# SchNet interaction block: gathered messages, scatter-add, residual softplus and layer normalisation

A Trainium2 kernel in raw Bass, and a series of changes to it. Each change is traced through the code, then its result is given.

`prepare` loads the tables, computes `h` as `x` times `w_in` plus a bias, builds index rows in bf16 halves, zeroes four `agg` replicas and sets a flag that says whether every group's `dst` values fit a window of 128 nodes. `edges` walks quads of 512 edges: the tensor engine makes the filter and merges edges with equal source inside each 128-edge tile, the scalar engine runs the softplus chain and stages the sums, the vector engine builds masks, targets and messages, and gpsimd scatters each tile into its own replica with an accumulating DMA. `finish` adds the replicas, applies the output weight and softplus, adds `x` and normalises each row. Semaphores order all of it: in `edges` and `finish` most start with `CREDIT` = 4, and `after(k)` = k + 5 is the count reached once quad k is done, so waits on `after(k - 2)` or `after(k - 4)` guard buffers of two or four slots.

## The kernel

This version passes the check below.

~~~python
from contextlib import ExitStack
import concourse.bass as bass
from concourse import mybir
ALU = mybir.AluOpType
ACT = mybir.ActivationFunctionType
AX_X = mybir.AxisListType.X
F32 = mybir.dt.float32
BF16 = mybir.dt.bfloat16
I32 = mybir.dt.int32
P = 128
QUAD = 4
QE = QUAD * P
GROUP = 2
GT = GROUP * QUAD
GE = GROUP * QE
REPLICAS = QUAD
EPS = 1e-5
C_SRC, C_WEIGHT, C_DUMMY, C_NODE = 0, GT, 2 * GT, 3 * GT
COLS = 3 * GT + 1
CREDIT = 4
HS = 5
def after(k):
    return k + CREDIT + 1
def quad_of(i, j):
    return i * (2 * GROUP) + j
def group_of(i, j):
    return i * 2 + j // GROUP
def prepare(nc, t):
    A_, S = t["dram"], t["sbuf"]
    cols_all, dst_all, ident, tri = S["cols_all"], S["dst_all"], S["ident"], S["tri"]
    nodes_pad, tiles, groups = t["nodes_pad"], t["tiles"], t["groups"]
    blocks = -(-groups // P)
    hi_mask = (-(-t["nodes"] // P) * P - 1)
    hi_mask = (1 << hi_mask.bit_length()) - P
    nq = nodes_pad // QE
    passes = nq // HS
    NA = A_["w_fT"].shape[0]
    assert nq % HS == 0 and hi_mask < (1 << 15)
    with ExitStack() as ctx:
        def sb(name, shape, dt):
            return ctx.enter_context(nc.sbuf_tensor(f"{name}_sb", shape, dt))
        def sem(name):
            return ctx.enter_context(nc.semaphore(f"{name}_sem"))
        nat = sb("nat", [P, 2, tiles], I32)
        hi_int = sb("hi_int", [P, tiles], I32)
        hi_row = sb("hi_row", [P, 2, tiles], BF16)
        lo_row = sb("lo_row", [P, 2, tiles], BF16)
        src_col = sb("src_col", [P, tiles], I32)
        w_col = sb("w_col", [P, tiles], F32)
        dst_g = sb("dst_g", [P, blocks, GE], I32)
        least = sb("least", [P, blocks], F32)
        most = sb("most", [P, blocks], F32)
        span = sb("span", [P, blocks], F32)
        wide = sb("wide", [P, blocks], F32)
        wide_any = sb("wide_any", [P, 1], F32)
        base_int = sb("base_int", [P, blocks], I32)
        base_bc = sb("base_bc", [P, groups], I32)
        part_i = sb("part_i", [P, 1], I32)
        part = sb("part", [P, 1], F32)
        dummy = sb("dummy_row", [P, 1], F32)
        ones_col = sb("ones_col", [P, 1], F32)
        ones_sq = sb("ones_sq", [P, P], F32)
        zeros = sb("zeros", [P, nodes_pad // 8], F32)
        xT = sb("xT", [P, HS, QE], F32)
        h_sb = sb("h_sb", [P, HS, QE], F32)
        w_in = sb("w_in", [P, P], F32)
        b_in = sb("b_in", [P, P], F32)
        h_ps = ctx.enter_context(nc.psum_tensor("h_ps", [P, HS, QE], F32))
        flag_ps = ctx.enter_context(nc.psum_tensor("flag_ps", [P, QE], F32))
        dstg_in, nat_in, dnat_in = sem("dstg_in"), sem("nat_in"), sem("dnat_in")
        col_in, w_in_sem, wts_in, tab_in = sem("col_in"), sem("w_in_sem"), sem("wts_in"), sem("tab_in")
        xT_in = [sem(f"xT_in{s}") for s in range(HS)]
        h_out = [sem(f"h_out{s}") for s in range(HS)]
        rows_out, base_out, base_in, basebc_in = (sem("rows_out"), sem("base_out"), sem("base_in"),
                                                  sem("basebc_in"))
        zeroed, zeros_set, part_set, dummy_set = sem("zeroed"), sem("zeros_set"), sem("part_set"), sem("dummy_set")
        consts_set, lims_set, lims_done, span_done = (sem("consts_set"), sem("lims_set"), sem("lims_done"),
                                                      sem("span_done"))
        base_done, flag_mm, flag_done, hi_masked = sem("base_done"), sem("flag_mm"), sem("flag_done"), sem("hi_masked")
        hi_done, lo_done, cols_set, h_mm, h_done = (sem("hi_done"), sem("lo_done"), sem("cols_set"), sem("h_mm"),
                                                    sem("h_done"))
        iota_done, attr_ones, sel_zero, sel_set = (sem("iota_done"), sem("attr_ones"), sem("sel_zero"),
                                                   sem("sel_set"))
        wf_zero, wf_in = sem("wf_zero"), sem("wf_in")
        masks_base, masks_done, weights_set = sem("masks_base"), sem("masks_done"), sem("weights_set")
        block = ctx.enter_context(nc.Block())
        @block.sync
        def _(sp):
            for b in range(blocks):
                n = min(P, groups - b * P)
                sp.dma_start(dst_g[0:n, b, :], A_["dst_g"][b * P:b * P + n]).then_inc(dstg_in, 16)
            sp.dma_start(w_in[:], A_["w_inT"]).then_inc(wts_in, 16)
            sp.dma_start(b_in[:], A_["b_in"]).then_inc(wts_in, 16)
            sp.dma_start(nat[:, 0, :], A_["src_nat"]).then_inc(nat_in, 16)
            sp.dma_start(nat[:, 1, :], A_["dst_nat"]).then_inc(dnat_in, 16)
            sp.dma_start(src_col[:], A_["src_col"]).then_inc(col_in, 16)
            sp.dma_start(w_col[:], A_["w_col"]).then_inc(w_in_sem, 16)
            sp.dma_start(dst_all[:], A_["dst_col"]).then_inc(tab_in, 16)
            sp.wait_ge(wf_zero, 1)
            for q in range(QUAD):
                sl = slice(q * P, (q + 1) * P)
                sp.dma_start(S["w_f"][q * NA:(q + 1) * NA, sl], A_["w_fT"]).then_inc(wf_in, 16)
                sp.dma_start(S["w_f"][QUAD * NA:QUAD * NA + 1, sl], A_["b_f"]).then_inc(wf_in, 16)
            sp.dma_start(S["w_out"][:], A_["w_outT"]).then_inc(tab_in, 16)
            sp.dma_start(S["b_out"][:], A_["b_out"]).then_inc(tab_in, 16)
            def load_x(i, s, again):
                if again:
                    sp.wait_ge(h_mm, i * HS + (s + 1 - HS))
                sp.dma_start(xT[:, s, :], A_["xT"][:, bass.ds(i * (HS * QE) + s * QE, QE)]).then_inc(xT_in[s], 16)
            for s in range(HS):
                load_x(0, s, False)
            sp.wait_ge(base_done, 1)
            for b in range(blocks):
                n = min(P, groups - b * P)
                sp.dma_start(A_["bases"][b * P:b * P + n], base_int[0:n, b:b + 1]).then_inc(base_out, 16)
            with sp.Fori(1, passes) as i:
                for s in range(HS):
                    load_x(i, s, True)
            sp.wait_ge(base_out, 16 * blocks)
            bases_row = A_["bases"].rearrange("g a -> a g")
            sp.dma_start(S["base_row"][:], bases_row[:, 0:groups]).then_inc(base_in, 16)
            sp.dma_start(base_bc[:], bases_row[:, 0:groups].broadcast_to([P, groups])).then_inc(basebc_in, 16)
            sp.wait_ge(hi_done, 2)
            sp.wait_ge(lo_done, 2)
            for a in range(2):
                for r, half in ((2 * a, hi_row), (2 * a + 1, lo_row)):
                    sp.dma_start(A_["rows"][r].rearrange("(p c) -> p c", p=P), half[:, a, :]).then_inc(rows_out, 16)
            sp.wait_ge(rows_out, 64)
            sp.wait_ge(base_in, 16)
            sp.wait_ge(tab_in, 48)
            sp.wait_ge(wf_in, 32 * QUAD)
        @block.gpsimd
        def _(pool):
            nc.gpsimd.memset(zeros[:], 0.0).then_inc(zeros_set, 1)
            nc.gpsimd.iota(part_i[:], pattern=[[0, 1]], base=0, channel_multiplier=1).then_inc(iota_done, 1)
            nc.gpsimd.memset(ones_sq[:], 1.0).then_inc(masks_base, 1)
            pool.wait_ge(zeros_set, 1)
            step = nodes_pad // 8
            for q in range(8):
                for r in range(REPLICAS):
                    flat = A_["agg"][r].rearrange("(p a) f -> p (a f)", p=P)
                    n = nodes_pad // 8
                    pool.dma_start(flat[:, q * n:(q + 1) * n], zeros[:]).then_inc(zeroed, 16)
            pool.wait_ge(masks_base, 1)
            nc.gpsimd.affine_select(out=tri[:], in_=ones_sq[:], compare_op=ALU.is_ge, fill=0.0, base=0,
                                    pattern=[[-1, P]], channel_multiplier=1).then_inc(masks_done, 1)
            nc.gpsimd.affine_select(out=ident[:], in_=ones_sq[:], compare_op=ALU.is_equal, fill=0.0, base=0,
                                    pattern=[[-1, P]], channel_multiplier=1).then_inc(masks_done, 1)
            pool.wait_ge(w_in_sem, 16)
            nc.gpsimd.tensor_copy(cols_all[:, :, C_WEIGHT:C_WEIGHT + GT],
                                  w_col[:].rearrange("p (g t) -> p g t", t=GT)).then_inc(weights_set, 1)
            pool.wait_ge(weights_set, 1)
            pool.wait_ge(masks_done, 2)
            pool.wait_ge(zeroed, 16 * 8 * REPLICAS)
        @block.scalar
        def _(act):
            def store_h(i, s):
                act.wait_ge(h_done, i * HS + (s + 1))
                rows = A_["h"][bass.ds(i * (HS * QE) + s * QE, QE)].rearrange("(p t) f -> p (t f)", t=QUAD)
                act.dma_start(rows, h_sb[:, s, :]).then_inc(h_out[s], 16)
            with act.Fori(0, passes) as i:
                for s in range(HS):
                    store_h(i, s)
            for a in range(2):
                act.wait_ge(hi_masked, a + 1)
                nc.scalar.copy(hi_row[:, a, :], hi_int[:]).then_inc(hi_done, 1)
            for s in range(HS):
                act.wait_ge(h_out[s], 16 * passes)
        @block.tensor
        def _(pe):
            pe.wait_ge(wts_in, 32)
            def products(i, s, again):
                pe.wait_ge(xT_in[s], i * 16 + 16)
                if again:
                    pe.wait_ge(h_done, i * HS + (s + 1 - HS))
                x_s = xT[:, s, :].rearrange("k (p t) -> k p t", t=QUAD)
                for q in range(QUAD):
                    mm = nc.tensor.matmul(h_ps[:, s, q * P:(q + 1) * P], x_s[:, :, q], w_in[:], start=True, stop=True)
                mm.then_inc(h_mm, 1)
            for s in range(HS):
                products(0, s, False)
            with pe.Fori(1, passes) as i:
                for s in range(HS):
                    products(i, s, True)
            pe.wait_ge(span_done, 3)
            nc.tensor.matmul(flag_ps[0:1, 0:1], wide_any[:], ones_col[:], start=True, stop=True).then_inc(flag_mm, 1)
        @block.vector
        def _(dve):
            nc.vector.memset(S["w_f"][:], 0.0).then_inc(wf_zero, 1)
            nc.vector.memset(least[:], 0.0).then_inc(lims_set, 1)
            nc.vector.memset(most[:], 0.0).then_inc(lims_set, 1)
            nc.vector.memset(ones_col[:], 1.0)
            nc.vector.memset(S["ones_row"][:], 1.0)
            nc.vector.memset(S["half"][:], 0.5)
            nc.vector.memset(S["minus_half"][:], -0.5)
            nc.vector.memset(S["attr"][:], 1.0)
            nc.vector.memset(S["sel_src"][:], 0.0).then_inc(sel_zero, 1)
            nc.vector.memset(S["sel_dst"][:], 1.0).then_inc(sel_zero, 1)
            dve.wait_ge(sel_zero, 2)
            nc.vector.memset(S["sel_src"][0:2, :], 1.0)
            nc.vector.memset(S["sel_dst"][0:2, :], 0.0).then_inc(sel_set, 1)
            dve.wait_ge(dstg_in, 16 * blocks)
            dve.wait_ge(lims_set, 2)
            for b in range(blocks):
                n = min(P, groups - b * P)
                nc.vector.tensor_reduce(least[0:n, b:b + 1], dst_g[0:n, b, :], AX_X, ALU.min).then_inc(lims_done, 1)
                nc.vector.tensor_reduce(most[0:n, b:b + 1], dst_g[0:n, b, :], AX_X, ALU.max).then_inc(lims_done, 1)
            dve.wait_ge(lims_done, 2 * blocks)
            nc.vector.tensor_copy(base_int[:], least[:]).then_inc(base_done, 1)
            nc.vector.tensor_tensor(span[:], most[:], least[:], ALU.subtract).then_inc(span_done, 1)
            dve.wait_ge(span_done, 1)
            nc.vector.tensor_scalar(wide[:], span[:], float(P - 1), None, ALU.is_gt).then_inc(span_done, 1)
            dve.wait_ge(span_done, 2)
            nc.vector.tensor_reduce(wide_any[:], wide[:], AX_X, ALU.add).then_inc(span_done, 1)
            def split(a, arrived):
                dve.wait_ge(arrived, 16)
                if a:
                    dve.wait_ge(hi_done, a)
                nc.vector.tensor_scalar(hi_int[:], nat[:, a, :], hi_mask, None, ALU.bitwise_and).then_inc(hi_masked, 1)
                dve.wait_ge(hi_masked, a + 1)
                nc.vector.tensor_tensor(lo_row[:, a, :], nat[:, a, :], hi_int[:], ALU.subtract).then_inc(lo_done, 1)
            def add_bias(i, s, again):
                dve.wait_ge(h_mm, i * HS + (s + 1))
                if again:
                    dve.wait_ge(h_out[s], i * 16)
                nc.vector.tensor_tensor(h_sb[:, s, :].rearrange("p (t f) -> p t f", t=QUAD),
                                        h_ps[:, s, :].rearrange("p (t f) -> p t f", t=QUAD),
                                        b_in[:].rearrange("p (a f) -> p a f", a=1).broadcast_to([P, QUAD, P]),
                                        ALU.add).then_inc(h_done, 1)
            dve.wait_ge(wts_in, 32)
            for s in range(HS):
                add_bias(0, s, False)
            with dve.Fori(1, passes) as i:
                for s in range(HS):
                    add_bias(i, s, True)
            split(0, nat_in)
            dve.wait_ge(iota_done, 1)
            nc.vector.tensor_copy(part[:], part_i[:]).then_inc(part_set, 1)
            dve.wait_ge(part_set, 1)
            nc.vector.tensor_scalar(dummy[:], part[:], float(t["nodes"]), None, ALU.add).then_inc(dummy_set, 1)
            dve.wait_ge(col_in, 16)
            nc.vector.tensor_copy(cols_all[:, :, C_SRC:C_SRC + GT],
                                  src_col[:].rearrange("p (g t) -> p g t", t=GT)).then_inc(cols_set, 1)
            dve.wait_ge(dummy_set, 1)
            nc.vector.tensor_scalar(cols_all[:, :, C_DUMMY:C_DUMMY + GT],
                                    src_col[:].rearrange("p (g t) -> p g t", t=GT), -1.0, dummy[:, 0:1],
                                    ALU.mult, ALU.add).then_inc(cols_set, 1)
            split(1, dnat_in)
            dve.wait_ge(flag_mm, 1)
            nc.vector.tensor_copy(S["flag"][:], flag_ps[0:1, 0:1]).then_inc(flag_done, 1)
            dve.wait_ge(basebc_in, 16)
            nc.vector.tensor_scalar(cols_all[:, :, C_NODE], base_bc[:], part[:, 0:1], None,
                                    ALU.add).then_inc(cols_set, 1)
            dve.wait_ge(cols_set, 3)
            dve.wait_ge(flag_done, 1)
            dve.wait_ge(sel_set, 1)
def edges(nc, t):
    A_, S = t["dram"], t["sbuf"]
    cols_all, dst_all, ident, tri = S["cols_all"], S["dst_all"], S["ident"], S["tri"]
    groups = t["groups"]
    quads = groups * GROUP
    passes = (groups - 1) // 2
    rest = quads - 4 * passes
    with ExitStack() as ctx:
        def sb(name, shape, dt):
            return ctx.enter_context(nc.sbuf_tensor(f"{name}_sb", shape, dt))
        def psum(name, shape):
            return ctx.enter_context(nc.psum_tensor(name, shape, F32))
        def sem(name):
            return ctx.enter_context(nc.semaphore(f"{name}_sem"))
        attr = S["attr"]
        KA = attr.shape[0]
        rows = sb("rows", [4, 2, GE], BF16)
        window = sb("window", [P, 2, P], F32)
        cols = sb("cols", [P, 2, COLS], F32)
        dst_i = sb("dst_i", [P, 2, GT], I32)
        onehot = sb("onehot", [P, 2, QE], F32)
        merge = sb("merge", [P, 2, QE], F32)
        count = sb("count", [P, 2, QUAD], F32)
        moved = sb("moved", [P, 2, QUAD], F32)
        target = sb("target", [P, 4, QUAD], I32)
        size = sb("size", [P, 2, QE], F32)
        expo = sb("expo", [P, 2, QE], F32)
        logp = sb("logp", [P, 2, QE], F32)
        filt = sb("filt", [P, QE], F32)
        gath = sb("gath", [P, 2, QE], F32)
        msg = sb("msg", [P, 2, QE], F32)
        stage = sb("stage", [P, 4, QE], F32)
        src_ps = psum("src_ps", [P, QE])
        dst_ps = psum("dst_ps", [P, QE])
        filt_ps = psum("filt_ps", [P, 2, QE])
        gath_ps = psum("gath_ps", [P, 2, QE])
        sum_ps = psum("sum_ps", [P, 2, QE])
        loads_in = [sem(f"loads_in{s}") for s in range(2)]
        gathered = [sem(f"gathered{s}") for s in range(2)]
        scattered = [sem(f"scattered{r}") for r in range(REPLICAS)]
        spread_done = sem("spread_done")
        onehot_done = sem("onehot_done")
        merge_done = sem("merge_done")
        target_done = sem("target_done")
        gather_done = sem("gather_done")
        linear_done = sem("linear_done")
        size_done, exp_done, log_done = sem("size_done"), sem("exp_done"), sem("log_done")
        filt_done = sem("filt_done")
        msg_done = sem("msg_done")
        sum_done = sem("sum_done")
        stage_done = sem("stage_done")
        landed = sem("landed")
        rows_asked = sem("rows_asked")
        moved_done = sem("moved_done")
        cols_done = sem("cols_done")
        block = ctx.enter_context(nc.Block())
        def both_ways(eng, body):
            wide = eng.value_load(S["flag"][0:1, 0:1], min_val=0, max_val=groups)
            with eng.If(wide == 0):
                body(True)
            with eng.Else():
                body(False)
        def steps(eng, step, local, head=()):
            for j in head:
                step(0, j, local)
            with eng.Fori(0, passes) as i:
                for j in range(4):
                    step(i, j, local)
            for j in range(rest):
                step(passes, j, local, last=True)
        def beyond(j, last):
            return last and j >= rest
        @block.sync
        def _(sp):
            def load(i, g, local):
                s = g % 2
                group = i * 2 + g
                sp.wait_ge(linear_done, after((group - 2) * GROUP + 1))
                sp.wait_ge(spread_done, after((group - 2) * GROUP + 1))
                sp.dma_start(attr[0:KA - 1, s, :], A_["attrT"][:, bass.ds(group * (GROUP * P), GROUP * P)]
                             ).then_inc(loads_in[s], 16)
                sp.dma_start(rows[:, s, :], A_["rows"][:, bass.ds(group * GE, GE)]).then_inc(loads_in[s], 16)
                if local:
                    sp.wait_ge(gather_done, after((group - 2) * GROUP + 1))
                    base = sp.value_load(S["base_row"][0:1, bass.ds(group, 1)], min_val=0, max_val=t["nodes"] - 1)
                    sp.dma_start(window[:, s, :], A_["h"][bass.ds(base, P)]).then_inc(loads_in[s], 16)
            def body(local):
                with sp.Fori(0, passes) as i:
                    for g in range(2):
                        load(i, g, local)
                for g in range(rest // GROUP):
                    load(passes, g, local)
            both_ways(sp, body)
        def loads(local):
            return 48 if local else 32
        @block.tensor
        def _(pe):
            for s in (spread_done, gather_done, linear_done, sum_done):
                pe.sem_inc(s, CREDIT)
            def arrived(i, j, local):
                pe.wait_ge(loads_in[(j // GROUP) % 2], (i + (j // GROUP) // 2 + 1) * loads(local))
            def spread(i, j, local):
                k, g, e = quad_of(i, j), (j // GROUP) % 2, (j % GROUP) * QE
                arrived(i, j, local)
                pe.wait_ge(merge_done, after(k - 1))
                nc.tensor.matmul(src_ps[:], S["sel_src"][:], rows[:, g, e:e + QE], start=True, stop=True)
                if local:
                    pe.wait_ge(onehot_done, after(k - 1))
                mm = nc.tensor.matmul(dst_ps[:], S["sel_dst"][:], rows[:, g, e:e + QE], start=True, stop=True)
                mm.then_inc(spread_done, 1)
            def linear(i, j, local):
                k, g, e = quad_of(i, j), (j // GROUP) % 2, (j % GROUP) * P
                arrived(i, j, local)
                pe.wait_ge(filt_done, after(k - 2))
                mm = nc.tensor.matmul(filt_ps[:, j % 2, :], attr[:, g, e:e + P], S["w_f"][:], start=True, stop=True)
                mm.then_inc(linear_done, 1)
            def gather(i, j, local):
                k, g = quad_of(i, j), (j // GROUP) % 2
                pe.wait_ge(onehot_done, after(k))
                pe.wait_ge(msg_done, after(k - 2))
                for q in range(QUAD):
                    mm = nc.tensor.matmul(gath_ps[:, j % 2, q * P:(q + 1) * P], onehot[:, j % 2, q * P:(q + 1) * P],
                                          window[:, g, :], start=True, stop=True)
                mm.then_inc(gather_done, 1)
            def merge_sources(i, j):
                k = quad_of(i, j)
                pe.wait_ge(merge_done, after(k))
                pe.wait_ge(msg_done, after(k))
                pe.wait_ge(stage_done, after(k - 2))
                for q in range(QUAD):
                    sl = slice(q * P, (q + 1) * P)
                    mm = nc.tensor.matmul(sum_ps[:, j % 2, sl], merge[:, j % 2, sl], msg[:, j % 2, sl],
                                          start=True, stop=True)
                mm.then_inc(sum_done, 1)
            def step(i, j, local, last=False):
                if local and not beyond(j + 1, last):
                    gather(i, j + 1, local)
                if not beyond(j + 2, last):
                    spread(i, j + 2, local)
                    linear(i, j + 2, local)
                if j >= 0:
                    merge_sources(i, j)
            def body(local):
                spread(0, 0, local)
                linear(0, 0, local)
                steps(pe, step, local, head=(-1,))
            both_ways(pe, body)
        @block.vector
        def _(dve):
            for s in (onehot_done, merge_done, target_done, filt_done, msg_done, moved_done, cols_done):
                dve.sem_inc(s, CREDIT)
            def begin(i, j, local):
                k, s, g, c = quad_of(i, j), j % 2, (j // GROUP) % 2, (j % GROUP) * QUAD
                group = group_of(i, j)
                if j % GROUP == 0:
                    dve.wait_ge(msg_done, after(k - 3))
                    if not local:
                        nc.vector.tensor_copy(dst_i[:, g, :], dst_all[:, bass.ds(group * GT, GT)])
                    nc.vector.tensor_copy(cols[:, g, :], cols_all[:, bass.ds(group, 1), :].rearrange("p a c -> p (a c)")
                                          ).then_inc(cols_done, 1)
                dve.wait_ge(cols_done, after(group))
                dve.wait_ge(spread_done, after(k))
                if local:
                    dve.wait_ge(gather_done, after(k - 2))
                    nc.vector.tensor_scalar(onehot[:, s, :], dst_ps[:], cols[:, g, C_NODE:C_NODE + 1], None,
                                            ALU.is_equal).then_inc(onehot_done, 1)
                dve.wait_ge(sum_done, after(k - 2))
                for q in range(QUAD):
                    sl = slice(q * P, (q + 1) * P)
                    ins = nc.vector.scalar_tensor_tensor(out=merge[:, s, sl], in0=src_ps[:, sl],
                                                         scalar=cols[:, g, C_SRC + c + q:C_SRC + c + q + 1],
                                                         in1=tri[:], op0=ALU.is_equal, op1=ALU.mult,
                                                         accum_out=count[:, s, q:q + 1])
                ins.then_inc(merge_done, 1)
            def targets_a(i, j):
                k, s, g, c = quad_of(i, j), j % 2, (j // GROUP) % 2, (j % GROUP) * QUAD
                dve.wait_ge(merge_done, after(k))
                nc.vector.scalar_tensor_tensor(out=moved[:, s, :], in0=count[:, s, :], scalar=1.5,
                                               in1=cols[:, g, C_DUMMY + c:C_DUMMY + c + QUAD],
                                               op0=ALU.is_gt, op1=ALU.mult).then_inc(moved_done, 1)
            def targets_b(i, j):
                k, s, g, c = quad_of(i, j), j % 2, (j // GROUP) % 2, (j % GROUP) * QUAD
                dve.wait_ge(moved_done, after(k))
                dve.wait_ge(landed, after(k - 4) * QUAD)
                nc.vector.tensor_tensor(target[:, j % 4, :], moved[:, s, :], cols[:, g, C_SRC + c:C_SRC + c + QUAD],
                                        ALU.add).then_inc(target_done, 1)
            def softplus(i, j):
                k, s = quad_of(i, j), j % 2
                dve.wait_ge(log_done, after(k))
                dve.wait_ge(msg_done, after(k - 1))
                nc.vector.scalar_tensor_tensor(out=filt[:], in0=filt_ps[:, s, :], scalar=0.0, in1=logp[:, s, :],
                                               op0=ALU.max, op1=ALU.add).then_inc(filt_done, 1)
            def messages(i, j, local):
                k, s, g, c = quad_of(i, j), j % 2, (j // GROUP) % 2, (j % GROUP) * QUAD
                dve.wait_ge(filt_done, after(k))
                if local:
                    dve.wait_ge(gather_done, after(k))
                else:
                    dve.wait_ge(gathered[s], (i * 2 + j // 2 + 1) * (16 * QUAD))
                dve.wait_ge(sum_done, after(k - 2))
                rows_of_h = gath_ps if local else gath
                for q in range(QUAD):
                    sl = slice(q * P, (q + 1) * P)
                    ins = nc.vector.scalar_tensor_tensor(out=msg[:, s, sl], in0=filt[:, sl],
                                                         scalar=cols[:, g, C_WEIGHT + c + q:C_WEIGHT + c + q + 1],
                                                         in1=rows_of_h[:, s, sl], op0=ALU.mult, op1=ALU.mult)
                ins.then_inc(msg_done, 1)
            def step(i, j, local, last=False):
                more = not beyond(j + 1, last)
                if more:
                    begin(i, j + 1, local)
                if j >= 0:
                    softplus(i, j)
                if more:
                    targets_a(i, j + 1)
                if j >= 0:
                    messages(i, j, local)
                if more:
                    targets_b(i, j + 1)
            both_ways(dve, lambda local: steps(dve, step, local, head=(-1,)))
        @block.scalar
        def _(act):
            for s in (size_done, exp_done, log_done, stage_done):
                act.sem_inc(s, CREDIT)
            def chain(i, j):
                k, s = quad_of(i, j), j % 2
                act.wait_ge(linear_done, after(k))
                act.wait_ge(exp_done, after(k - 2))
                nc.scalar.activation(size[:, s, :], filt_ps[:, s, :], ACT.Abs).then_inc(size_done, 1)
                act.wait_ge(size_done, after(k))
                act.wait_ge(log_done, after(k - 2))
                nc.scalar.activation(expo[:, s, :], size[:, s, :], ACT.Exp, scale=-1.0).then_inc(exp_done, 1)
                act.wait_ge(exp_done, after(k))
                act.wait_ge(filt_done, after(k - 2))
                nc.scalar.activation(logp[:, s, :], expo[:, s, :], ACT.Ln, bias=S["half"][:, 0:1],
                                     scale=0.5).then_inc(log_done, 1)
            def stage_sums(i, j):
                k = quad_of(i, j)
                act.wait_ge(sum_done, after(k))
                act.wait_ge(landed, after(k - 4) * QUAD)
                nc.scalar.copy(stage[:, j % 4, :], sum_ps[:, j % 2, :]).then_inc(stage_done, 1)
            def step(i, j, local, last=False):
                if not beyond(j + 1, last):
                    chain(i, j + 1)
                if j >= 0:
                    stage_sums(i, j)
            nc.scalar.preload_act_table_set("natural_log_exp_and_others")
            both_ways(act, lambda local: steps(act, step, local, head=(-1,)))
        @block.gpsimd
        def _(pool):
            pool.sem_inc(landed, CREDIT * QUAD)
            def gather_rows(i, j):
                k, s, g, c = quad_of(i, j), j % 2, (j // GROUP) % 2, (j % GROUP) * QUAD
                pool.wait_ge(cols_done, after(group_of(i, j)))
                pool.wait_ge(msg_done, after(k - 2))
                pool.sem_inc(rows_asked, 1)
                for q in range(QUAD):
                    nc.gpsimd.indirect_dma_start(
                        gath[:, s, q * P:(q + 1) * P], None, A_["h"],
                        bass.IndirectOffsetOnAxis(ap=dst_i[:, g, c + q:c + q + 1], axis=0)).then_inc(gathered[s], 16)
            def add(i, j, first):
                k = quad_of(i, j)
                pool.wait_ge(target_done, after(k))
                pool.wait_ge(stage_done, after(k))
                for q in range(QUAD):
                    if not first:
                        pool.wait_ge(scattered[q], k * 16)
                        pool.sem_inc(landed, 1)
                    nc.gpsimd.indirect_dma_start(
                        A_["agg"][q], bass.IndirectOffsetOnAxis(ap=target[:, j % 4, q:q + 1], axis=0),
                        stage[:, j % 4, q * P:(q + 1) * P], None, compute_op=ALU.add).then_inc(scattered[q], 16)
            def step(i, j, local, last=False, first=False):
                if not local and not beyond(j + 1, last):
                    gather_rows(i, j + 1)
                add(i, j, first)
            def body(local):
                if not local:
                    gather_rows(0, 0)
                for j in range(4):
                    step(0, j, local, first=(j == 0))
                with pool.Fori(1, passes) as i:
                    for j in range(4):
                        step(i, j, local)
                for j in range(rest):
                    step(passes, j, local, last=True)
                for q in range(REPLICAS):
                    pool.wait_ge(scattered[q], 16 * quads)
            both_ways(pool, body)
def finish(nc, t):
    A_, S = t["dram"], t["sbuf"]
    ident = S["ident"]
    nodes = t["nodes"]
    nq = -(-nodes // QE)
    passes = (nq - 2) // 4
    rest = nq - 4 * passes
    tail = nodes - (nq - 1) * QE
    assert tail % QUAD == 0
    NIN = REPLICAS + 1
    with ExitStack() as ctx:
        def sb(name, shape, dt=F32):
            return ctx.enter_context(nc.sbuf_tensor(f"{name}_sb", shape, dt))
        def psum(name, shape):
            return ctx.enter_context(nc.psum_tensor(name, shape, F32))
        def sem(name):
            return ctx.enter_context(nc.semaphore(f"{name}_sem"))
        part_sum = sb("part_sum", [P, 4, REPLICAS, QE])
        x_in = sb("x_in", [P, 4, QE])
        pair_a = sb("pair_a", [P, 2, QE])
        pair_b = sb("pair_b", [P, 2, QE])
        aggT = sb("aggT", [P, 2, QE])
        size = sb("n_size", [P, 2, QE])
        expo = sb("n_expo", [P, 2, QE])
        logp = sb("n_logp", [P, 2, QE])
        soft = sb("soft", [P, QE])
        res = sb("res", [P, QE])
        stats = sb("stats", [P, QUAD, 6])
        moments = sb("moments", [P, 2, QUAD, 2])
        rstd = sb("rstd", [P, 2, QUAD])
        varep = sb("varep", [P, 2, QUAD])
        normed = sb("normed", [P, 4, QE])
        aggT_ps = psum("aggT_ps", [P, 2, QE])
        out_ps = psum("out_ps", [P, 2, QE])
        parts_in = [sem(f"parts_in{s}") for s in range(4)]
        stored = [sem(f"stored{s}") for s in range(4)]
        pair_a_done, pair_b_done = sem("pair_a_done"), sem("pair_b_done")
        turned, turned_sb, linear_done = sem("turned"), sem("turned_sb"), sem("n_linear_done")
        size_done, exp_done, log_done = sem("n_size_done"), sem("n_exp_done"), sem("n_log_done")
        soft_done, res_done, stats_done, moments_done = (sem("soft_done"), sem("res_done"), sem("stats_done"),
                                                         sem("moments_done"))
        varep_done, rstd_done, norm_done = sem("varep_done"), sem("rstd_done"), sem("norm_done")
        block = ctx.enter_context(nc.Block())
        def steps(eng, step, head=()):
            for j in head:
                step(0, j)
            with eng.Fori(0, passes) as i:
                for j in range(4):
                    step(i, j)
            for j in range(rest):
                step(passes, j, last=True)
        def beyond(j, last):
            return last and j >= rest
        @block.sync
        def _(sp):
            def step(i, j, last=False):
                k, s = quad_of(i, j), j % 4
                n = tail // QUAD if last and j == rest - 1 else P
                at = bass.ds(k * QE, n * QUAD)
                sp.wait_ge(pair_a_done, after(k - 4))
                sp.wait_ge(pair_b_done, after(k - 4))
                for r in range(REPLICAS):
                    sp.dma_start(part_sum[:, s, r, :], A_["agg"][r][bass.ds(k * QE, QE)].rearrange(
                        "(p t) f -> p (t f)", t=QUAD)).then_inc(parts_in[s], 16)
                sp.wait_ge(res_done, after(k - 4))
                sp.dma_start(x_in[0:n, s, :], A_["x"][at].rearrange("(p t) f -> p (t f)", t=QUAD)
                             ).then_inc(parts_in[s], 16)
            steps(sp, step)
        @block.gpsimd
        def _(pool):
            for s in (pair_b_done, rstd_done):
                pool.sem_inc(s, CREDIT)
            def add_pair(i, j):
                k, s = quad_of(i, j), j % 4
                pool.wait_ge(parts_in[s], (i + j // 4 + 1) * (16 * NIN))
                pool.wait_ge(turned, after(k - 2))
                nc.gpsimd.tensor_tensor(pair_b[:, j % 2, :], part_sum[:, s, 2, :], part_sum[:, s, 3, :],
                                        ALU.add).then_inc(pair_b_done, 1)
            def step(i, j, last=False):
                if not beyond(j + 2, last):
                    add_pair(i, j + 2)
                k = quad_of(i, j)
                pool.wait_ge(varep_done, after(k))
                nc.gpsimd.tensor_tensor(rstd[:, j % 2, :], varep[:, j % 2, :], S["minus_half"][:],
                                        ALU.pow).then_inc(rstd_done, 1)
            add_pair(0, 0)
            add_pair(0, 1)
            steps(pool, step)
        @block.tensor
        def _(pe):
            for s in (turned, linear_done):
                pe.sem_inc(s, CREDIT)
            def turn(i, j):
                k, s = quad_of(i, j), j % 2
                pe.wait_ge(pair_a_done, after(k))
                pe.wait_ge(pair_b_done, after(k))
                pe.wait_ge(turned_sb, after(k - 2))
                for q in range(QUAD):
                    sl = slice(q * P, (q + 1) * P)
                    nc.tensor.matmul(aggT_ps[:, s, sl], pair_a[:, s, sl], ident[:], start=True, stop=False)
                    mm = nc.tensor.matmul(aggT_ps[:, s, sl], pair_b[:, s, sl], ident[:], start=False, stop=True)
                mm.then_inc(turned, 1)
            def linear(i, j):
                k, s = quad_of(i, j), j % 2
                pe.wait_ge(turned_sb, after(k))
                pe.wait_ge(soft_done, after(k - 2))
                for q in range(QUAD):
                    sl = slice(q * P, (q + 1) * P)
                    nc.tensor.matmul(out_ps[:, s, sl], aggT[:, s, sl], S["w_out"][:], start=True, stop=False)
                    mm = nc.tensor.matmul(out_ps[:, s, sl], S["ones_row"][:], S["b_out"][:], start=False, stop=True)
                mm.then_inc(linear_done, 1)
            def step(i, j, last=False):
                if not beyond(j + 1, last):
                    turn(i, j + 1)
                if j >= 0:
                    linear(i, j)
            steps(pe, step, head=(-1,))
        @block.scalar
        def _(act):
            nc.scalar.preload_act_table_set("natural_log_exp_and_others")
            for s in (turned_sb, size_done, exp_done, log_done):
                act.sem_inc(s, CREDIT)
            def copy_turned(i, j):
                k, s = quad_of(i, j), j % 2
                act.wait_ge(turned, after(k))
                act.wait_ge(linear_done, after(k - 2))
                nc.scalar.copy(aggT[:, s, :], aggT_ps[:, s, :]).then_inc(turned_sb, 1)
            def chain(i, j):
                k, s = quad_of(i, j), j % 2
                act.wait_ge(linear_done, after(k))
                act.wait_ge(exp_done, after(k - 2))
                nc.scalar.activation(size[:, s, :], out_ps[:, s, :], ACT.Abs).then_inc(size_done, 1)
                act.wait_ge(size_done, after(k))
                act.wait_ge(log_done, after(k - 2))
                nc.scalar.activation(expo[:, s, :], size[:, s, :], ACT.Exp, scale=-1.0).then_inc(exp_done, 1)
                act.wait_ge(exp_done, after(k))
                act.wait_ge(soft_done, after(k - 2))
                nc.scalar.activation(logp[:, s, :], expo[:, s, :], ACT.Ln, bias=S["half"][:, 0:1],
                                     scale=0.5).then_inc(log_done, 1)
            def store(i, j, last=False):
                k, s = quad_of(i, j), j % 4
                n = tail // QUAD if last and j == rest - 1 else P
                act.wait_ge(norm_done, after(k))
                act.dma_start(A_["out"][bass.ds(k * QE, n * QUAD)].rearrange("(p t) f -> p (t f)", t=QUAD),
                              normed[0:n, s, :]).then_inc(stored[s], 16)
            def step(i, j, last=False):
                if not beyond(j + 1, last):
                    copy_turned(i, j + 1)
                if j >= 0:
                    chain(i, j)
                    store(i, j, last)
            steps(act, step, head=(-1,))
            for s in range(4):
                act.wait_ge(stored[s], 16 * -(-(nq - s) // 4))
        @block.vector
        def _(dve):
            for s in (pair_a_done, soft_done, res_done, stats_done, moments_done, varep_done, norm_done):
                dve.sem_inc(s, CREDIT)
            def add_pair(i, j):
                k, s = quad_of(i, j), j % 4
                dve.wait_ge(parts_in[s], (i + j // 4 + 1) * (16 * NIN))
                dve.wait_ge(turned, after(k - 2))
                nc.vector.tensor_tensor(pair_a[:, j % 2, :], part_sum[:, s, 0, :], part_sum[:, s, 1, :],
                                        ALU.add).then_inc(pair_a_done, 1)
            def normalise(i, j, again, add_next):
                k, s = quad_of(i, j), j % 2
                dve.wait_ge(log_done, after(k))
                dve.wait_ge(res_done, after(k - 1))
                nc.vector.scalar_tensor_tensor(out=soft[:], in0=out_ps[:, s, :], scalar=0.0, in1=logp[:, s, :],
                                               op0=ALU.max, op1=ALU.add).then_inc(soft_done, 1)
                dve.wait_ge(soft_done, after(k))
                dve.wait_ge(norm_done, after(k - 1))
                nc.vector.tensor_tensor(res[:], soft[:], x_in[:, j % 4, :], ALU.add).then_inc(res_done, 1)
                dve.wait_ge(res_done, after(k))
                for q in range(QUAD):
                    ins = nc.vector.bn_stats(stats[:, q, :], res[:, q * P:(q + 1) * P])
                ins.then_inc(stats_done, 1)
                dve.wait_ge(stats_done, after(k))
                if add_next:
                    add_pair(i, j + 2)
                for q in range(QUAD):
                    ins = nc.vector.bn_aggr(moments[:, s, q, :], stats[:, q, :])
                ins.then_inc(moments_done, 1)
                dve.wait_ge(moments_done, after(k))
                nc.vector.tensor_scalar(varep[:, s, :], moments[:, s, :, 1], EPS, None, ALU.add).then_inc(varep_done, 1)
                dve.wait_ge(rstd_done, after(k))
                if again:
                    dve.wait_ge(stored[j % 4], (i + j // 4) * 16)
                for q in range(QUAD):
                    sl = slice(q * P, (q + 1) * P)
                    ins = nc.vector.tensor_scalar(normed[:, j % 4, sl], res[:, sl], moments[:, s, q, 0:1],
                                                  rstd[:, s, q:q + 1], ALU.subtract, ALU.mult)
                ins.then_inc(norm_done, 1)
            def step(i, j, last=False, again=True):
                normalise(i, j, again, add_next=not beyond(j + 2, last))
            add_pair(0, 0)
            add_pair(0, 1)
            for j in range(4):
                step(0, j, again=False)
            with dve.Fori(1, passes) as i:
                for j in range(4):
                    step(i, j)
            for j in range(rest):
                step(passes, j, last=True)
def schnet_block(nc, xT, x, dst_g, src_nat, dst_nat, src_col, dst_col, w_col, attrT, w_inT, b_in, w_fT, b_f, w_outT,
                 b_out, out):
    nodes = x.shape[0]
    groups = dst_g.shape[0]
    edges_pad = groups * GE
    nodes_pad = xT.shape[1]
    KA = QUAD * w_fT.shape[0] + 1
    assert nodes_pad >= nodes + P
    with ExitStack() as ctx:
        def sb(name, shape, dt=F32):
            return ctx.enter_context(nc.sbuf_tensor(f"{name}_sb", shape, dt))
        dram = dict(xT=xT, x=x, dst_g=dst_g, src_nat=src_nat, dst_nat=dst_nat, src_col=src_col, dst_col=dst_col,
                    w_col=w_col, attrT=attrT, w_inT=w_inT, b_in=b_in, w_fT=w_fT, b_f=b_f, w_outT=w_outT, b_out=b_out, out=out)
        dram["h"] = nc.dram_tensor("h", (nodes_pad, P), F32, kind="Internal").ap()
        dram["rows"] = nc.dram_tensor("index_rows", (4, edges_pad), BF16, kind="Internal").ap()
        dram["bases"] = nc.dram_tensor("bases", (-(-groups // P) * P, 1), I32, kind="Internal").ap()
        dram["agg"] = [nc.dram_tensor(f"agg{r}", (nodes_pad, P), F32, kind="Internal").ap() for r in range(REPLICAS)]
        sbuf = dict(
            cols_all=sb("cols_all", [P, groups, COLS]),
            dst_all=sb("dst_all", [P, groups * GT], I32),
            attr=sb("attr", [KA, 2, GROUP * P]),
            ident=sb("ident", [P, P]),
            tri=sb("tri", [P, P]),
            w_f=sb("w_f", [KA, QE]),
            w_out=sb("w_out", [P, P]),
            b_out=sb("b_out", [1, P]),
            ones_row=sb("ones_row", [1, P]),
            half=sb("half", [P, 1]),
            minus_half=sb("minus_half", [P, QUAD]),
            sel_src=sb("sel_src", [4, P], BF16),
            sel_dst=sb("sel_dst", [4, P], BF16),
            base_row=sb("base_row", [1, groups], I32),
            flag=sb("flag", [1, 1], I32),
        )
        t = dict(dram=dram, sbuf=sbuf, nodes=nodes, nodes_pad=nodes_pad, groups=groups, tiles=groups * GT)
        prepare(nc, t)
        edges(nc, t)
        finish(nc, t)
def layouts(x, src, dst, edge_attr_20, edge_weight, L0_gnn_W_in, L0_gnn_b_in, L0_gnn_W_f, L0_gnn_b_f, L0_gnn_W_out,
            L0_gnn_b_out):
    import numpy as np
    nodes, E = x.shape[0], src.shape[0]
    groups = -(-E // GE)
    pad = groups * GE - E
    nodes_pad = -(-(nodes + P) // (HS * QE)) * (HS * QE)
    src = np.pad(np.asarray(src), (0, pad), mode="edge")
    dst = np.pad(np.asarray(dst), (0, pad), mode="edge")
    w = np.pad(np.asarray(edge_weight), (0, pad))
    attr = np.pad(np.asarray(edge_attr_20), ((0, pad), (0, 0)))
    c = np.ascontiguousarray
    return {
        "xT": c(np.pad(np.asarray(x), ((0, nodes_pad - nodes), (0, 0))).T),
        "x": c(x),
        "dst_g": c(dst.reshape(groups, GE)),
        "src_nat": c(src.reshape(P, -1)),
        "dst_nat": c(dst.reshape(P, -1)),
        "src_col": c(src.reshape(-1, P).T),
        "dst_col": c(dst.reshape(-1, P).T),
        "w_col": c(w.reshape(-1, P).T),
        "attrT": c(attr.reshape(groups * GROUP, QUAD, P, -1).transpose(1, 3, 0, 2).reshape(-1, groups * GROUP * P)),
        "w_inT": c(np.asarray(L0_gnn_W_in).T),
        "b_in": c(np.tile(np.asarray(L0_gnn_b_in)[None, :], (P, 1))),
        "w_fT": c(np.asarray(L0_gnn_W_f).T),
        "b_f": c(np.asarray(L0_gnn_b_f)[None, :]),
        "w_outT": c(np.asarray(L0_gnn_W_out).T),
        "b_out": c(np.asarray(L0_gnn_b_out)[None, :]),
    }
def kernel(**inputs):
    import concourse.bacc as _bacc
    from concourse.bass_utils import run_bass_kernel_spmd as _run
    nc = _bacc.Bacc("TRN2", target_bir_lowering=False, num_devices=1)
    arrays = {f"in_{n}": a for n, a in layouts(**inputs).items()}
    args = [nc.dram_tensor(n, a.shape, mybir.dt.from_np(a.dtype), kind="ExternalInput").ap() for n, a in arrays.items()]
    out = nc.dram_tensor("out", inputs["x"].shape, F32, kind="ExternalOutput").ap()
    schnet_block(nc, *args, out)
    return _run(nc, [arrays], core_ids=[0]).results[0]["out"]
~~~

## The check

Each version is built for the chip and then run in the instruction-level simulator with its race detector on. The run must end, and the outputs must be finite and agree with the reference within bounds. A version can fail by a data race (a PSUM bank conflict among them), a semaphore race, a deadlock, NaN or inf, wrong values, a read of memory that it has not written, or a refusal by the build. The simulator fills memory that was never written with NaN and refuses most reads of bytes that still belong to an earlier tile.

## Change 1, to the kernel above

~~~diff
--- before.py
+++ after.py
@@ -186,7 +186,6 @@
             nc.tensor.matmul(flag_ps[0:1, 0:1], wide_any[:], ones_col[:], start=True, stop=True).then_inc(flag_mm, 1)
         @block.vector
         def _(dve):
-            nc.vector.memset(S["w_f"][:], 0.0).then_inc(wf_zero, 1)
             nc.vector.memset(least[:], 0.0).then_inc(lims_set, 1)
             nc.vector.memset(most[:], 0.0).then_inc(lims_set, 1)
             nc.vector.memset(ones_col[:], 1.0)
~~~

The change removes the vector engine's memset of `w_f` to zero in `prepare`, together with the increment of `wf_zero` attached to it. Two things are to be checked: whether every element of `w_f` that the matmul in `linear` reads has been written, and whether `sp.wait_ge(wf_zero, 1)` has an increment that satisfies it.

Two kinds of load write `w_f`: for each `q`, rows `q * NA` to `(q + 1) * NA` in the 128 columns `sl`, and row `QUAD * NA` in the same columns. `linear` reads all of `S["w_f"][:]`, shaped `[KA, QE]` with `KA` equal to 4 * `NA` + 1. Each of the first 4 * `NA` rows therefore has 128 written columns and 384 that nothing writes, which the simulator holds as NaN. That is a fault, but `linear` stands in `edges`, and `prepare` has to end first.

The only increment of `wf_zero` was on the removed memset, so it stays 0 while `sp.wait_ge(wf_zero, 1)` asks for 1. Sync stops there, ahead of `load_x(0, s, False)`, and `xT_in[0]` stays 0. `wts_in` does reach 32, because its loads precede the wait; the tensor engine then asks 16 of `xT_in[0]` and stops.

So `h_mm` stays 0 and the vector engine stops in `add_bias`, asking for 1. `h_done` stays 0 and the scalar engine stops in `store_h`, asking for 1. No queue holds an increment of `wf_zero`: `prepare` deadlocks before `w_f` is ever read.

Verdict: it deadlocks.

Result: the version deadlocked.

~~~text
DeadlockException: Deadlock detected!
simulate(): machine quiescent with 45 timeline(s) still parked — deadlock:
  core 0 I-264: parked on DeviceAcquire { device: Engine { engine: PE, component: WAIT_STAGE }, role: OTHER, parts: DeviceParts { mask: 65535, mode: 0 } }
  core 0 I-264: parked on SemWait { wait: SyncWait { sync_type: semaphore, id: 107, ant_name: Some("xT_in0_sem"), wait_mode: sem_ge_imm, wait_value: Some(16), wait_reg: None }, receive_overhead_ns: 29 }
  core 0 I-265: parked on DeviceAcquire { device: Engine { engine: PE, component: WAIT_STAGE }, role: OTHER, parts: DeviceParts { mask: 65535, mode: 0 } }
  core 0 I-266: parked on DeviceAcquire { device: Engine { engine: PE, component: WAIT_STAGE }, role: OTHER, parts: DeviceParts { mask: 65535, mode: 0 } }
[cut]
~~~

## Change 2, to the kernel above

~~~diff
--- before.py
+++ after.py
@@ -34,7 +34,6 @@
     hi_mask = (1 << hi_mask.bit_length()) - P
     nq = nodes_pad // QE
     passes = nq // HS
-    NA = A_["w_fT"].shape[0]
     assert nq % HS == 0 and hi_mask < (1 << 15)
     with ExitStack() as ctx:
         def sb(name, shape, dt):
@@ -96,11 +95,7 @@
             sp.dma_start(src_col[:], A_["src_col"]).then_inc(col_in, 16)
             sp.dma_start(w_col[:], A_["w_col"]).then_inc(w_in_sem, 16)
             sp.dma_start(dst_all[:], A_["dst_col"]).then_inc(tab_in, 16)
-            sp.wait_ge(wf_zero, 1)
-            for q in range(QUAD):
-                sl = slice(q * P, (q + 1) * P)
-                sp.dma_start(S["w_f"][q * NA:(q + 1) * NA, sl], A_["w_fT"]).then_inc(wf_in, 16)
-                sp.dma_start(S["w_f"][QUAD * NA:QUAD * NA + 1, sl], A_["b_f"]).then_inc(wf_in, 16)
+            sp.dma_start(S["w_f"][:], A_["w_fT"]).then_inc(tab_in, 16)
             sp.dma_start(S["w_out"][:], A_["w_outT"]).then_inc(tab_in, 16)
             sp.dma_start(S["b_out"][:], A_["b_out"]).then_inc(tab_in, 16)
             def load_x(i, s, again):
@@ -127,8 +122,7 @@
                     sp.dma_start(A_["rows"][r].rearrange("(p c) -> p c", p=P), half[:, a, :]).then_inc(rows_out, 16)
             sp.wait_ge(rows_out, 64)
             sp.wait_ge(base_in, 16)
-            sp.wait_ge(tab_in, 48)
-            sp.wait_ge(wf_in, 32 * QUAD)
+            sp.wait_ge(tab_in, 64)
         @block.gpsimd
         def _(pool):
             nc.gpsimd.memset(zeros[:], 0.0).then_inc(zeros_set, 1)
@@ -186,7 +180,6 @@
             nc.tensor.matmul(flag_ps[0:1, 0:1], wide_any[:], ones_col[:], start=True, stop=True).then_inc(flag_mm, 1)
         @block.vector
         def _(dve):
-            nc.vector.memset(S["w_f"][:], 0.0).then_inc(wf_zero, 1)
             nc.vector.memset(least[:], 0.0).then_inc(lims_set, 1)
             nc.vector.memset(most[:], 0.0).then_inc(lims_set, 1)
             nc.vector.memset(ones_col[:], 1.0)
@@ -333,8 +326,7 @@
                 group = i * 2 + g
                 sp.wait_ge(linear_done, after((group - 2) * GROUP + 1))
                 sp.wait_ge(spread_done, after((group - 2) * GROUP + 1))
-                sp.dma_start(attr[0:KA - 1, s, :], A_["attrT"][:, bass.ds(group * (GROUP * P), GROUP * P)]
-                             ).then_inc(loads_in[s], 16)
+                sp.dma_start(attr[0:KA - 1, s, :], A_["attrT"][:, bass.ds(group * GE, GE)]).then_inc(loads_in[s], 16)
                 sp.dma_start(rows[:, s, :], A_["rows"][:, bass.ds(group * GE, GE)]).then_inc(loads_in[s], 16)
                 if local:
                     sp.wait_ge(gather_done, after((group - 2) * GROUP + 1))
@@ -365,10 +357,12 @@
                 mm = nc.tensor.matmul(dst_ps[:], S["sel_dst"][:], rows[:, g, e:e + QE], start=True, stop=True)
                 mm.then_inc(spread_done, 1)
             def linear(i, j, local):
-                k, g, e = quad_of(i, j), (j // GROUP) % 2, (j % GROUP) * P
+                k, g, e = quad_of(i, j), (j // GROUP) % 2, (j % GROUP) * QE
                 arrived(i, j, local)
                 pe.wait_ge(filt_done, after(k - 2))
-                mm = nc.tensor.matmul(filt_ps[:, j % 2, :], attr[:, g, e:e + P], S["w_f"][:], start=True, stop=True)
+                for q in range(QUAD):
+                    mm = nc.tensor.matmul(filt_ps[:, j % 2, q * P:(q + 1) * P], attr[:, g, e + q * P:e + (q + 1) * P],
+                                          S["w_f"][:], start=True, stop=True)
                 mm.then_inc(linear_done, 1)
             def gather(i, j, local):
                 k, g = quad_of(i, j), (j // GROUP) % 2
@@ -746,19 +740,19 @@
                     step(i, j)
             for j in range(rest):
                 step(passes, j, last=True)
-def schnet_block(nc, xT, x, dst_g, src_nat, dst_nat, src_col, dst_col, w_col, attrT, w_inT, b_in, w_fT, b_f, w_outT,
+def schnet_block(nc, xT, x, dst_g, src_nat, dst_nat, src_col, dst_col, w_col, attrT, w_inT, b_in, w_fT, w_outT,
                  b_out, out):
     nodes = x.shape[0]
     groups = dst_g.shape[0]
     edges_pad = groups * GE
     nodes_pad = xT.shape[1]
-    KA = QUAD * w_fT.shape[0] + 1
+    KA = w_fT.shape[0]
     assert nodes_pad >= nodes + P
     with ExitStack() as ctx:
         def sb(name, shape, dt=F32):
             return ctx.enter_context(nc.sbuf_tensor(f"{name}_sb", shape, dt))
         dram = dict(xT=xT, x=x, dst_g=dst_g, src_nat=src_nat, dst_nat=dst_nat, src_col=src_col, dst_col=dst_col,
-                    w_col=w_col, attrT=attrT, w_inT=w_inT, b_in=b_in, w_fT=w_fT, b_f=b_f, w_outT=w_outT, b_out=b_out, out=out)
+                    w_col=w_col, attrT=attrT, w_inT=w_inT, b_in=b_in, w_fT=w_fT, w_outT=w_outT, b_out=b_out, out=out)
         dram["h"] = nc.dram_tensor("h", (nodes_pad, P), F32, kind="Internal").ap()
         dram["rows"] = nc.dram_tensor("index_rows", (4, edges_pad), BF16, kind="Internal").ap()
         dram["bases"] = nc.dram_tensor("bases", (-(-groups // P) * P, 1), I32, kind="Internal").ap()
@@ -766,10 +760,10 @@
         sbuf = dict(
             cols_all=sb("cols_all", [P, groups, COLS]),
             dst_all=sb("dst_all", [P, groups * GT], I32),
-            attr=sb("attr", [KA, 2, GROUP * P]),
+            attr=sb("attr", [KA, 2, GE]),
             ident=sb("ident", [P, P]),
             tri=sb("tri", [P, P]),
-            w_f=sb("w_f", [KA, QE]),
+            w_f=sb("w_f", [KA, P]),
             w_out=sb("w_out", [P, P]),
             b_out=sb("b_out", [1, P]),
             ones_row=sb("ones_row", [1, P]),
@@ -805,11 +799,10 @@
         "src_col": c(src.reshape(-1, P).T),
         "dst_col": c(dst.reshape(-1, P).T),
         "w_col": c(w.reshape(-1, P).T),
-        "attrT": c(attr.reshape(groups * GROUP, QUAD, P, -1).transpose(1, 3, 0, 2).reshape(-1, groups * GROUP * P)),
+        "attrT": c(attr.T),
         "w_inT": c(np.asarray(L0_gnn_W_in).T),
         "b_in": c(np.tile(np.asarray(L0_gnn_b_in)[None, :], (P, 1))),
-        "w_fT": c(np.asarray(L0_gnn_W_f).T),
-        "b_f": c(np.asarray(L0_gnn_b_f)[None, :]),
+        "w_fT": c(np.concatenate([np.asarray(L0_gnn_W_f).T, np.asarray(L0_gnn_b_f)[None, :]])),
         "w_outT": c(np.asarray(L0_gnn_W_out).T),
         "b_out": c(np.asarray(L0_gnn_b_out)[None, :]),
     }
~~~

The change replaces the block-diagonal `w_f` and its one matmul per quad with a `[KA, P]` weight, its bias as last row, and four matmuls over a re-laid `attr`. Two things are to be checked: whether `tab_in` reaches 64 exactly when all four of its loads have landed, and whether each `attr` slice in `linear` matches its edges in `filt_ps` and carries a row of ones.

Four loads increment `tab_in` by 16: `dst_all`, `w_f`, `w_out` and `b_out`. Their sum is 64, so `sp.wait_ge(tab_in, 64)` passes only when all four have given their full count; the Trainium skill's DMA page states that only the full count means the data landed. The `w_f` load fills all of `[KA, P]`, since `w_fT` now carries `b_f` as its last row and `KA` is its row count. No zero fill is needed, and the wait on `wf_zero` left together with its increment.

`attrT` is `attr.T`, so column `group * GE` + n is edge n of the group. With `e` = `(j % GROUP) * QE`, slice `q` takes edges `e + q * P` onward into `filt_ps` columns `q * P` onward, the tile order that `rows` and `cols` use. Loads write `attr[0:KA - 1, s, :]` only, so row `KA - 1` keeps the 1.0 of the memset in `prepare` and multiplies the bias row.

The four outputs share one 2 KiB bank in disjoint columns. A starting matmul clears the bank's written-bits, not its data, so finished slices survive. Matmuls complete in program order, so the increment on the last covers all four.

Verdict: it passes the check.

Result: the version passed the check.

## Change 3, on top of change 2

~~~diff
--- before.py
+++ after.py
@@ -80,7 +80,6 @@
                                                     sem("h_done"))
         iota_done, attr_ones, sel_zero, sel_set = (sem("iota_done"), sem("attr_ones"), sem("sel_zero"),
                                                    sem("sel_set"))
-        wf_zero, wf_in = sem("wf_zero"), sem("wf_in")
         masks_base, masks_done, weights_set = sem("masks_base"), sem("masks_done"), sem("weights_set")
         block = ctx.enter_context(nc.Block())
         @block.sync
@@ -299,7 +298,6 @@
         sum_done = sem("sum_done")
         stage_done = sem("stage_done")
         landed = sem("landed")
-        rows_asked = sem("rows_asked")
         moved_done = sem("moved_done")
         cols_done = sem("cols_done")
         block = ctx.enter_context(nc.Block())
@@ -405,6 +403,9 @@
                 if j % GROUP == 0:
                     dve.wait_ge(msg_done, after(k - 3))
                     if not local:
+                        for r in range(2):
+                            pass
+                        dve.wait_ge(landed, after(k - 4))
                         nc.vector.tensor_copy(dst_i[:, g, :], dst_all[:, bass.ds(group * GT, GT)])
                     nc.vector.tensor_copy(cols[:, g, :], cols_all[:, bass.ds(group, 1), :].rearrange("p a c -> p (a c)")
                                           ).then_inc(cols_done, 1)
@@ -431,7 +432,7 @@
             def targets_b(i, j):
                 k, s, g, c = quad_of(i, j), j % 2, (j // GROUP) % 2, (j % GROUP) * QUAD
                 dve.wait_ge(moved_done, after(k))
-                dve.wait_ge(landed, after(k - 4) * QUAD)
+                dve.wait_ge(landed, after(k - 4))
                 nc.vector.tensor_tensor(target[:, j % 4, :], moved[:, s, :], cols[:, g, C_SRC + c:C_SRC + c + QUAD],
                                         ALU.add).then_inc(target_done, 1)
             def softplus(i, j):
@@ -487,23 +488,21 @@
             def stage_sums(i, j):
                 k = quad_of(i, j)
                 act.wait_ge(sum_done, after(k))
-                act.wait_ge(landed, after(k - 4) * QUAD)
+                act.wait_ge(landed, after(k - 4))
                 nc.scalar.copy(stage[:, j % 4, :], sum_ps[:, j % 2, :]).then_inc(stage_done, 1)
             def step(i, j, local, last=False):
                 if not beyond(j + 1, last):
                     chain(i, j + 1)
                 if j >= 0:
                     stage_sums(i, j)
-            nc.scalar.preload_act_table_set("natural_log_exp_and_others")
             both_ways(act, lambda local: steps(act, step, local, head=(-1,)))
         @block.gpsimd
         def _(pool):
-            pool.sem_inc(landed, CREDIT * QUAD)
+            pool.sem_inc(landed, CREDIT)
             def gather_rows(i, j):
                 k, s, g, c = quad_of(i, j), j % 2, (j // GROUP) % 2, (j % GROUP) * QUAD
                 pool.wait_ge(cols_done, after(group_of(i, j)))
                 pool.wait_ge(msg_done, after(k - 2))
-                pool.sem_inc(rows_asked, 1)
                 for q in range(QUAD):
                     nc.gpsimd.indirect_dma_start(
                         gath[:, s, q * P:(q + 1) * P], None, A_["h"],
@@ -515,7 +514,8 @@
                 for q in range(QUAD):
                     if not first:
                         pool.wait_ge(scattered[q], k * 16)
-                        pool.sem_inc(landed, 1)
+                        if q == QUAD - 1:
+                            pool.sem_inc(landed, 1)
                     nc.gpsimd.indirect_dma_start(
                         A_["agg"][q], bass.IndirectOffsetOnAxis(ap=target[:, j % 4, q:q + 1], axis=0),
                         stage[:, j % 4, q * P:(q + 1) * P], None, compute_op=ALU.add).then_inc(scattered[q], 16)
@@ -606,7 +606,7 @@
             steps(sp, step)
         @block.gpsimd
         def _(pool):
-            for s in (pair_b_done, rstd_done):
+            for s in (pair_b_done, varep_done, rstd_done):
                 pool.sem_inc(s, CREDIT)
             def add_pair(i, j):
                 k, s = quad_of(i, j), j % 4
@@ -618,6 +618,9 @@
                 if not beyond(j + 2, last):
                     add_pair(i, j + 2)
                 k = quad_of(i, j)
+                pool.wait_ge(moments_done, after(k))
+                nc.gpsimd.tensor_scalar(varep[:, j % 2, :], moments[:, j % 2, :, 1], EPS, None,
+                                        ALU.add).then_inc(varep_done, 1)
                 pool.wait_ge(varep_done, after(k))
                 nc.gpsimd.tensor_tensor(rstd[:, j % 2, :], varep[:, j % 2, :], S["minus_half"][:],
                                         ALU.pow).then_inc(rstd_done, 1)
@@ -714,13 +717,11 @@
                     ins = nc.vector.bn_stats(stats[:, q, :], res[:, q * P:(q + 1) * P])
                 ins.then_inc(stats_done, 1)
                 dve.wait_ge(stats_done, after(k))
+                for q in range(QUAD):
+                    ins = nc.vector.bn_aggr(moments[:, s, q, :], stats[:, q, :])
+                ins.then_inc(moments_done, 1)
                 if add_next:
                     add_pair(i, j + 2)
-                for q in range(QUAD):
-                    ins = nc.vector.bn_aggr(moments[:, s, q, :], stats[:, q, :])
-                ins.then_inc(moments_done, 1)
-                dve.wait_ge(moments_done, after(k))
-                nc.vector.tensor_scalar(varep[:, s, :], moments[:, s, :, 1], EPS, None, ALU.add).then_inc(varep_done, 1)
                 dve.wait_ge(rstd_done, after(k))
                 if again:
                     dve.wait_ge(stored[j % 4], (i + j // 4) * 16)
~~~

The change counts `landed` once per quad, drops the preload of the activation tables in `edges`, and moves the `varep` computation in `finish` to gpsimd. Two things are to be checked: whether each wait on `landed` implies that all four scatters of quad `k - 4` are complete, and whether `varep_done` reaches `after(k)` only once `varep` of quad `k` is written.

`landed` starts at 4 and gains 1 in each `add` after the first, at `q == QUAD - 1`, once `pool.wait_ge(scattered[q], k * 16)` has passed for all four `q`. The waits ask `after(k - 4)` = k + 1, which needs k - 3 increments. The last comes from `add` of quad k - 3, whose waits prove quads 0 to k - 4 complete in every replica. That place holds.

In `finish`, gpsimd now gives `varep_done` its `CREDIT` of 4, but the vector engine's list still names `varep_done` and gives 4 more. For quad 0, gpsimd's wait on `moments_done` lies behind the vector engine's credits, so `varep_done` stands at 8. `pool.wait_ge(varep_done, after(k))` asks 5. It is satisfied before the `tensor_scalar` that writes `varep` has completed, and stays three ahead for every later quad.

The `ALU.pow` instruction thus reads `varep` with no semaphore ordering it behind that write, which is a data race. The skill's GPSIMD page describes stale reads of partitions that a different core wrote; here both instructions use the same partitions, but the check's race detector requires the ordering.

Verdict: it fails with a data race.

Result: the version failed with a data race.

~~~text
RaceCondition: Single-core race (core 0)
READ(varep_sb) without proper synchronization with prior op WRITE(varep_sb) which is Pool instruction #3175, but this READ is only synchronized with Pool instructions through #3173.
Prior Instruction I-2353 :  PL TensorScalarPtr wait:S[moments_done_sem]>=R[Pool_tmp_2348] out=[dt.float32@varep_sb_set:[[8, 128], [1, 4]]] in=[dt.float32@moments_sb_set+1:[[16, 128], [2, 4]], 0.00001] op0=AluOpType.add reverse0=False op1=AluOpType.bypass reverse1=False apply_transpose=False is_tensor_scalar_addr=False is_scalar_tensor_tensor=False is_tensor_tensor_scan=False negate_second_output=False  update:S[varep_done_sem]++1
[cut]
~~~

## Change 4, on top of change 2

~~~diff
--- before.py
+++ after.py
@@ -80,7 +80,6 @@
                                                     sem("h_done"))
         iota_done, attr_ones, sel_zero, sel_set = (sem("iota_done"), sem("attr_ones"), sem("sel_zero"),
                                                    sem("sel_set"))
-        wf_zero, wf_in = sem("wf_zero"), sem("wf_in")
         masks_base, masks_done, weights_set = sem("masks_base"), sem("masks_done"), sem("weights_set")
         block = ctx.enter_context(nc.Block())
         @block.sync
@@ -487,14 +486,13 @@
             def stage_sums(i, j):
                 k = quad_of(i, j)
                 act.wait_ge(sum_done, after(k))
-                act.wait_ge(landed, after(k - 4) * QUAD)
+                act.wait_ge(landed, after(k - 4))
                 nc.scalar.copy(stage[:, j % 4, :], sum_ps[:, j % 2, :]).then_inc(stage_done, 1)
             def step(i, j, local, last=False):
                 if not beyond(j + 1, last):
                     chain(i, j + 1)
                 if j >= 0:
                     stage_sums(i, j)
-            nc.scalar.preload_act_table_set("natural_log_exp_and_others")
             both_ways(act, lambda local: steps(act, step, local, head=(-1,)))
         @block.gpsimd
         def _(pool):
~~~

The change drops the factor `QUAD` from the `landed` wait in `stage_sums`, and removes two unused semaphores and the activation-table preload in `edges`. Two things are to be checked: whether the `Abs`, `Exp` and `Ln` activations in `chain` run with a table set that holds them, and whether the scatters of quad `k - 4` have finished reading `stage` before `stage_sums` rewrites that slot.

`chain` runs `Abs`, `Exp` and `Ln` and names no table set itself. The Trainium skill's ScalarE page says that a pass of the compiler back end puts a load before every activation that needs one, that `natural_log_exp_and_others` holds both exp and ln, and that abs is in every set. The preload line is therefore not what makes the right tables active. The removed `wf_zero` and `wf_in` have no user left.

`landed` starts at 16 and gains 4 per quad from quad 1 on, so the wait for `after(k - 4)` = k + 1 in `stage_sums` proves little by itself. The preceding `act.wait_ge(sum_done, after(k))` does more: `merge_sources` of quad k first waits on `msg_done` for quad k. On the vector engine, `messages` of quad k stands after `targets_b` of quad k, which waits `landed` for `after(k - 4) * QUAD` = 4k + 4.

That is 16 plus 4(k - 3) increments, the last made in `add` of quad k - 3 after `scattered[q]` reached (k - 3) * 16 in all four replicas. Quads 0 to k - 4 are then scattered. The chain gpsimd, vector, tensor, scalar orders each rewrite of a `stage` slot behind its readers.

Verdict: it passes the check.

Result: the version passed the check.

## Change 5, on top of change 4

~~~diff
--- before.py
+++ after.py
@@ -298,7 +298,6 @@
         sum_done = sem("sum_done")
         stage_done = sem("stage_done")
         landed = sem("landed")
-        rows_asked = sem("rows_asked")
         moved_done = sem("moved_done")
         cols_done = sem("cols_done")
         block = ctx.enter_context(nc.Block())
@@ -404,6 +403,9 @@
                 if j % GROUP == 0:
                     dve.wait_ge(msg_done, after(k - 3))
                     if not local:
+                        for r in range(2):
+                            pass
+                        dve.wait_ge(landed, after(k - 4))
                         nc.vector.tensor_copy(dst_i[:, g, :], dst_all[:, bass.ds(group * GT, GT)])
                     nc.vector.tensor_copy(cols[:, g, :], cols_all[:, bass.ds(group, 1), :].rearrange("p a c -> p (a c)")
                                           ).then_inc(cols_done, 1)
@@ -430,7 +432,7 @@
             def targets_b(i, j):
                 k, s, g, c = quad_of(i, j), j % 2, (j // GROUP) % 2, (j % GROUP) * QUAD
                 dve.wait_ge(moved_done, after(k))
-                dve.wait_ge(landed, after(k - 4) * QUAD)
+                dve.wait_ge(landed, after(k - 4))
                 nc.vector.tensor_tensor(target[:, j % 4, :], moved[:, s, :], cols[:, g, C_SRC + c:C_SRC + c + QUAD],
                                         ALU.add).then_inc(target_done, 1)
             def softplus(i, j):
@@ -496,12 +498,11 @@
             both_ways(act, lambda local: steps(act, step, local, head=(-1,)))
         @block.gpsimd
         def _(pool):
-            pool.sem_inc(landed, CREDIT * QUAD)
+            pool.sem_inc(landed, CREDIT)
             def gather_rows(i, j):
                 k, s, g, c = quad_of(i, j), j % 2, (j // GROUP) % 2, (j % GROUP) * QUAD
                 pool.wait_ge(cols_done, after(group_of(i, j)))
                 pool.wait_ge(msg_done, after(k - 2))
-                pool.sem_inc(rows_asked, 1)
                 for q in range(QUAD):
                     nc.gpsimd.indirect_dma_start(
                         gath[:, s, q * P:(q + 1) * P], None, A_["h"],
@@ -513,7 +514,8 @@
                 for q in range(QUAD):
                     if not first:
                         pool.wait_ge(scattered[q], k * 16)
-                        pool.sem_inc(landed, 1)
+                        if q == QUAD - 1:
+                            pool.sem_inc(landed, 1)
                     nc.gpsimd.indirect_dma_start(
                         A_["agg"][q], bass.IndirectOffsetOnAxis(ap=target[:, j % 4, q:q + 1], axis=0),
                         stage[:, j % 4, q * P:(q + 1) * P], None, compute_op=ALU.add).then_inc(scattered[q], 16)
@@ -604,7 +606,7 @@
             steps(sp, step)
         @block.gpsimd
         def _(pool):
-            for s in (pair_b_done, rstd_done):
+            for s in (pair_b_done, varep_done, rstd_done):
                 pool.sem_inc(s, CREDIT)
             def add_pair(i, j):
                 k, s = quad_of(i, j), j % 4
@@ -616,6 +618,9 @@
                 if not beyond(j + 2, last):
                     add_pair(i, j + 2)
                 k = quad_of(i, j)
+                pool.wait_ge(moments_done, after(k))
+                nc.gpsimd.tensor_scalar(varep[:, j % 2, :], moments[:, j % 2, :, 1], EPS, None,
+                                        ALU.add).then_inc(varep_done, 1)
                 pool.wait_ge(varep_done, after(k))
                 nc.gpsimd.tensor_tensor(rstd[:, j % 2, :], varep[:, j % 2, :], S["minus_half"][:],
                                         ALU.pow).then_inc(rstd_done, 1)
@@ -653,7 +658,6 @@
             steps(pe, step, head=(-1,))
         @block.scalar
         def _(act):
-            nc.scalar.preload_act_table_set("natural_log_exp_and_others")
             for s in (turned_sb, size_done, exp_done, log_done):
                 act.sem_inc(s, CREDIT)
             def copy_turned(i, j):
@@ -690,7 +694,7 @@
                 act.wait_ge(stored[s], 16 * -(-(nq - s) // 4))
         @block.vector
         def _(dve):
-            for s in (pair_a_done, soft_done, res_done, stats_done, moments_done, varep_done, norm_done):
+            for s in (pair_a_done, soft_done, res_done, stats_done, moments_done, norm_done):
                 dve.sem_inc(s, CREDIT)
             def add_pair(i, j):
                 k, s = quad_of(i, j), j % 4
@@ -712,13 +716,11 @@
                     ins = nc.vector.bn_stats(stats[:, q, :], res[:, q * P:(q + 1) * P])
                 ins.then_inc(stats_done, 1)
                 dve.wait_ge(stats_done, after(k))
+                for q in range(QUAD):
+                    ins = nc.vector.bn_aggr(moments[:, s, q, :], stats[:, q, :])
+                ins.then_inc(moments_done, 1)
                 if add_next:
                     add_pair(i, j + 2)
-                for q in range(QUAD):
-                    ins = nc.vector.bn_aggr(moments[:, s, q, :], stats[:, q, :])
-                ins.then_inc(moments_done, 1)
-                dve.wait_ge(moments_done, after(k))
-                nc.vector.tensor_scalar(varep[:, s, :], moments[:, s, :, 1], EPS, None, ALU.add).then_inc(varep_done, 1)
                 dve.wait_ge(rstd_done, after(k))
                 if again:
                     dve.wait_ge(stored[j % 4], (i + j // 4) * 16)
~~~

The change counts `landed` once per quad, moves the `varep` computation and its credit to gpsimd, and removes the activation-table preload in `finish`. Two things are to be checked: whether each wait on `landed` implies that all four scatters of quad `k - 4` are complete, and whether `moments_done`, `varep_done` and `rstd_done` order every access to `moments`, `varep` and `rstd` across the two engines.

`landed` starts at 4 and gains 1 per `add` from quad 1 on, at `q == QUAD - 1`, after `scattered[q]` has reached k * 16 for every `q`. A wait for `after(k - 4)` = k + 1 needs k - 3 increments, so `add` of quad k - 3 has passed its four waits, and quads 0 to k - 4 are complete. Each replica's next scatter is issued after that wait, so no later DMA fills the count. The new wait in `begin` needs targets and sums of quad k - 3, whose vector work lies in earlier steps.

Only gpsimd credits `varep_done`: it holds k + 4 until the add of quad k brings `after(k)` = k + 5, so the power reads written `varep`. That add waits on `moments_done` for quad k, and the vector engine reads `moments` and `rstd` only after `rstd_done` for quad k, which implies both.

For reuse, `bn_aggr` of quad k follows waits on `rstd_done` and `norm_done` for quad k - 1. The earlier add, power and `normed` reads are finished by then, and gpsimd's writes of quad k wait on that `bn_aggr`. `stats` is safe too: `rstd_done` for quad k - 1 implies its `bn_aggr` completed.

Verdict: it passes the check.

Result: the version passed the check.
